# A change to a kernel

A Trainium2 kernel in raw Bass. Each change is traced through the code before it is run; then its result is given, and at the end why.

## The inputs

From the reference program:

~~~python
kernel_name = 'mk_sandwich_d1_jaxref_r8_dd99a0'
~~~

The reference program's inputs, by name, type and shape:

~~~text
L0_attn_hidden_states: float32 [16, 512, 128]
L0_attn_Wq: float32 [128, 1024]
L0_attn_Wk: float32 [128, 256]
L0_attn_Wv: float32 [128, 256]
L0_attn_Wo: float32 [1024, 128]
L0_attn_Wg1: float32 [128, 16]
L0_attn_Wg2: float32 [16, 256]
L0_attn_bg2: float32 [256]
L0_attn_g_norm_weight: float32 [64]
L0_ffn_router_w: float32 [8, 128]
L0_ffn_router_b: float32 [8]
L0_ffn_gate_w: float32 [8, 512, 128]
L0_ffn_up_w: float32 [8, 512, 128]
L0_ffn_down_w: float32 [8, 128, 512]
~~~

## The kernel

This version passes the check below. Parts that the changes do not touch are left out, as marked.

~~~python
from contextlib import ExitStack
import numpy as np
import concourse.bass as bass
from concourse import mybir
P = 128
F32 = mybir.dt.float32
U32 = mybir.dt.uint32
I32 = mybir.dt.int32
BF16 = mybir.dt.bfloat16
ALU = mybir.AluOpType
ACT = mybir.ActivationFunctionType
LOG_EXP = "natural_log_exp_and_others"
SILU = "silu_and_others"
AX = mybir.AxisListType.X
D = 64
C = 64
HID = 128
LOW = 16
PAIRS = 2
R = 4
E = 8
FF = 512
FB = FF // P
ROWS = 256
XW = HID + 2
NORM_EPS = 1e-6
LN_EPS = 1e-5
GATE_NORMALIZER = 16.0
C_IDENT, C_MASK, C_TRI, C_IOTA, C_SCAN = 0, 128, 192, 320, 328
C_EPS_HEAD, C_EPS_LN = C_SCAN + 1024, C_SCAN + 1025
C_BASE = C_SCAN + 1026
C_ONES = C_BASE + 8
C_GOAL = C_ONES + 8
C_PAD = C_GOAL + 8
PAD_ROWS = 6
TJ = 8
C_END = C_PAD + PAD_ROWS
def build(nc, x, wq, wk, wv, wo, wg1, wg2, bg2, gnorm, rw, rb, wgate, wup, wdown, consts, out):
    S, L, _ = x.shape
    NC = L // C
    NT = L // P
    T = S * L
    CAP = T + ROWS
    TILES = 2 * T // ROWS + E
    TC = T // P // TJ
    ctx = ExitStack()
    with ctx:
        def sb(name, shape, dt=F32):
            return ctx.enter_context(nc.sbuf_tensor(name, shape, dt))
        def ps(name, shape):
            return ctx.enter_context(nc.psum_tensor(name, shape, F32))
        def sem(name):
            return ctx.enter_context(nc.semaphore(name))
        xs_dram = nc.dram_tensor("expert_rows", (E * CAP + ROWS, XW), F32).ap()
        ys_dram = nc.dram_tensor("expert_out", (2 * T + ROWS, HID), F32).ap()
        x1_dram = nc.dram_tensor("after_attention", (T, HID), F32).ap()
# ... lines 57 to 72 left out
        ident = cst[:, C_IDENT:C_IDENT + P]
# ... lines 74 to 84 left out
        arena = sb("arena", [P, TC, TJ, HID])
        flat = arena[:].rearrange("p n j h -> p (n j h)")
        def gate_view(n):
            return flat[:, n * PAIRS * L:(n + 1) * PAIRS * L].rearrange("p (a l) -> p a l", a=PAIRS)
# ... lines 89 to 110 left out
        x1n = sb("x1n", [P, 2, NT, XW])
# ... lines 112 to 115 left out
        top_f = sb("top_f", [P, NT, 8])
        pick = sb("pick", [P, 2, NT, E])
        both = sb("both", [P, NT, E], BF16)
# ... lines 119 to 122 left out
        rowi = sb("rowi", [P, 2, NT], U32)
        diff = sb("diff", [P, NT])
        ediff = sb("ediff", [P, NT])
        den = sb("den", [P, NT])
        gts = sb("gts", [P, 2, NT])
        goal = sb("goal", [P, 2, NT])
        cnt = sb("cnt", [P, E])
        cnt_i = sb("cnt_i", [P, E], I32)
        til_i = sb("til_i", [P, E], I32)
        til = sb("til", [P, E])
        cum = sb("cum", [P, E])
        cum_i = sb("cum_i", [P, E], U32)
        end_i = sb("end_i", [P, E], U32)
        xt = sb("xt", [P, 2, XW])
        tail_next = sb("tail_next", [P, 2, 2])
        tail = sb("tail", [P, 2, 2])
        xtT = sb("xtT", [P, ROWS])
        y = sb("y", [P, 2, HID])
        sil = kJ[:].rearrange("p n a j -> p (n a j)")[:, 0:FB * ROWS].rearrange("p (f n) -> p f n", f=FB)
        hT = vJ[:].rearrange("p n a j -> p (n a j)")[:, 0:FB * ROWS].rearrange("p (f n) -> p f n", f=FB)
        tst = sb("tst", [P, TJ, 6])
        tmv = sb("tmv", [P, 2, TJ, 2])
        tln = sb("tln", [P, 2, TJ])
        trs = sb("trs", [P, 2, TJ])
        toff = sb("toff", [P, 2, TJ])
        W = TJ * HID
        def pieces(*homes):
            return [home[:, k * W:(k + 1) * W] for home in homes for k in range(home.shape[1] // W)]
        ya = pieces(qT[:].rearrange("p a n r c -> p (a n r c)"), kT[:].rearrange("p a n j -> p (a n j)"),
                    S_mid[:].rearrange("p n a j -> p (n a j)"))
        yb = pieces(wgate_sb[:].rearrange("p e f -> p (e f)"), wup_sb[:].rearrange("p e f -> p (e f)"))
        pA = [ps(f"pA{n}", [P, PAIRS, R * C]) for n in range(2)]
        pO = [ps(f"pO{n}", [P, 4, P]) for n in range(2)]
        pJ = [ps(f"pJ{n}", [P, 512]) for n in range(2)]
        pT = ps("pT", [P, 512])
        pW = ps("pW", [P, 512])
        four = [pA[0][:].rearrange("p a c -> p (a c)"), pA[1][:].rearrange("p a c -> p (a c)"), pJ[0][:], pJ[1][:]]
        key_bank = [pO[0][:].rearrange("p k v -> p (k v)"), pO[1][:].rearrange("p k v -> p (k v)"), pT[:]]
        key_bank.append(key_bank[0])
        def query_turn(n):
            b = n if n < 2 else 1 + n // 2 if n % 2 else None
            return b if b is not None and b < PAIRS * R else None
        def state_turn(n):
            c = n // 2 - 1 if n % 2 == 0 and n >= 2 else None
            return c
        block = ctx.enter_context(nc.Block())
        tail_ready = sem("tail_ready")
        goal_ready = sem("goal_ready")
        copied = sem("copied")
        tail_next_ready = sem("tail_next_ready")
        tail_kept = sem("tail_kept")
        y_free = sem("y_free")
        c_in = [sem(f"c_in{n}") for n in range(TC)]
        x1_back = sem("x1_back")
        c_off = sem("c_off")
        settled = sem("settled")
        rows_free = sem("rows_free")
        vJ_zero = sem("vJ_zero")
        weights_in = sem("weights_in")
# ... lines 182 to 265 left out
        xt_ready = sem("xt_ready")
# ... lines 267 to 271 left out
        y_out = sem("y_out")
        c_sum = sem("c_sum")
        c_stat = sem("c_stat")
        c_lnv = sem("c_lnv")
        c_rstd = sem("c_rstd")
        c_norm = sem("c_norm")
        c_res = sem("c_res")
        c_out = sem("c_out")
        FIRST = 1
        def at_start(j):
            return isinstance(j, int) and j == 0
        def settle(eng):
            eng.sem_inc(settled, 1)
        xv = x.rearrange("s (t p) h -> s p t h", p=P)
        x1v = x1_dram.rearrange("(s t p) h -> s p t h", p=P, t=NT)
        def seq(v, i):
            return v[bass.ds(i, 1)].rearrange("a p t h -> p (a t) h")
        def wide(ap, *shape):
            return ap.to_broadcast(list(shape))
        WEIGHTS = [(wq_sb, wq), (wk_sb, wk), (wv_sb, wv), (wo_sb, wo), (wg1_sb, wg1), (wg2_sb, wg2),
                   (bg2_sb, bg2), (gn_sb, gnorm), (rw_sb, rw), (rb_sb, rb.to_broadcast([P, E])), (cst, consts)]
        BIG = [(wgate_sb, wgate), (wup_sb, wup), (wdown_sb, wdown)]
        @block.sync
        def _(sp):
# ... lines 296 to 329 left out
            def load_rows(first):
                sp.dma_start(xt[:], xs_dram[bass.ds(first, ROWS)].rearrange("(t p) h -> p t h", p=P))\
                  .then_inc(xt_in, 16)
            def load_tile(e, t):
                sp.wait_ge(xt_psum, FIRST + t)
                settle(sp)
                sp.wait_ge(tail_next_ready, FIRST + t)
                settle(sp)
                if e == 0:
                    load_rows(t * ROWS)
                else:
                    load_rows(nc.s_assert_within(
                        (t - ends[e - 1]) * ROWS + e * CAP, min_val=e * CAP, max_val=(e + 1) * CAP - ROWS,
                        skip_runtime_bounds_check_because="tile t of expert e lies in its own rows"))
# ... lines 344 to 348 left out
            settle(sp)
            sp.wait_ge(tail_next_ready, FIRST + total)
            settle(sp)
            load_rows(E * CAP)
            sp.wait_ge(xt_in, total * 16 + 16)
            settle(sp)
            sp.wait_ge(y_out, total * 32)
            settle(sp)
            ysum = ys_dram[0:2 * T].rearrange("(k p n m) h -> k n p (m h)", k=2, p=P, m=TJ)
            ob = out.rearrange("s l h -> (s l) h").rearrange("(p n m) h -> n p (m h)", p=P, m=TJ)
            for n in range(TC):
                sp.dma_start(ya[n], ysum[0, n]).then_inc(c_in[n], 16)
                sp.dma_start(yb[n], ysum[1, n]).then_inc(c_in[n], 16)
            for n in range(TC):
                sp.wait_ge(c_res, n + 1)
                sp.dma_start(ob[n], ya[n]).then_inc(c_out, 16)
            sp.wait_ge(c_out, TC * 16)
        @block.tensor
        def _(pe):
            mm, tr = nc.tensor.matmul, nc.tensor.transpose
            def norm_transposes(j):
                pe.wait_ge(xn_ready, j * NT + NT)
                if not at_start(j):
                    pe.wait_ge(x1nT_ready, FIRST + j - 1)
                for t in range(NT):
                    last = tr(pW[:, t * P:(t + 1) * P], xn[:, t, :], ident)
                last.then_inc(xnT_psum, 1)
            def gate_weights():
                mm(pT[:, 0:PAIRS * P], wg1_sb[:], wg2_sb[:].rearrange("k p j -> k (p j)"), start=True, stop=True)\
                    .then_inc(w12_psum, 1)
            def gate_logits(j, p, routed=False):
                if p == 0:
                    pe.wait_ge(xnT_ready, j + 1)
                elif routed:
                    pe.wait_ge(base_ready, FIRST + j - 1)
                mm(pJ[p][:], w12_sb[:, p, :], xnT[:], start=True, stop=True).then_inc(z_psum, 1)
            def project_keys(j):
                pe.wait_ge(relz_ready, j * 2 + 2)
                for p in range(PAIRS):
                    mm(pJ[p][:], wk_sb[:, p, :], xnT[:], start=True, stop=True).then_inc(k_psum, 1)
            def project_values(j):
                if not at_start(j):
                    pe.wait_ge(a_ready, j * NC)
                for g in range(NT // 2):
                    for t in range(2):
                        last = mm(pA[g][:, t, :], xnT[:, (2 * g + t) * P:(2 * g + t + 1) * P], wv_sb[:],
                                  start=True, stop=True)
                    last.then_inc(v_psum, 1)
# ... lines 397 to 428 left out
            def scores(i, c):
                pe.wait_ge(q_ready, i * 8 + 8)
                if c >= 2:
                    pe.wait_ge(a_ready, i * NC + c - 1)
                for p in range(PAIRS):
                    last = mm(pA[c % 2][:, p, :], kT[:, p, c, :],
                              qT[:, p, c, :, :].rearrange("p r c -> p (r c)"), start=True, stop=True)
                last.then_inc(a_psum, 1)
# ... lines 437 to 452 left out
            def out_transposes(i, c):
                pe.wait_ge(on_ready, i * NC + c + 1)
                if c > 0:
                    pe.wait_ge(ot_ready, i * NC + c)
                for k in range(4):
                    last = tr(pT[:, k * P:(k + 1) * P], on[:, c % 2, k, :], ident)
                last.then_inc(ot_psum, 1)
# ... lines 460 to 493 left out
            def router_transposes(i):
                pe.wait_ge(x1n_ready, FIRST + i * NT + NT)
                for t in range(NT):
                    last = tr(pW[:, t * P:(t + 1) * P], x1n[:, 0, t, 0:HID], ident)
                last.then_inc(x1nT_psum, 1)
            def logits(i):
                pe.wait_ge(x1nT_ready, FIRST + i + 1)
                for t in range(NT):
                    last = mm(pJ[1][:, t * E:(t + 1) * E], x1nT[:, t, :], rw_sb[:], start=True, stop=True)
                last.then_inc(logit_psum, 1)
            def ranks(i):
                pe.wait_ge(both_ready, i + 1)
                for t in range(NT + 1):
                    o = pJ[1][:, t * E:(t + 1) * E]
                    for u in range(min(t, NT)):
                        last = mm(o, ones[:], both[:, u, :], start=(u == 0), stop=(t == NT and u == NT - 1))
                    if t < NT:
                        last = mm(o, tri[:], both[:, t, :], start=(t == 0), stop=True)
                last.then_inc(rank_psum, 1)
# ... lines 513 to 523 left out
            def turn(i, routed):
                chunks(i, True, routed)
                project_keys(i + 1)
                out_transposes(i, NC - 1)
                project_values(i + 1)
                key_transposes(i + 1)
                merge_heads(i, NT - 1, True)
                project_queries_and_states(i + 1)
# ... lines 532 to 541 left out
            def rows_transposed(t):
                pe.wait_ge(xt_in, t * 16 + 16)
                for k in range(2):
                    last = tr(pT[:, k * P:(k + 1) * P], xt[:, k, 0:HID], ident)
                last.then_inc(xt_psum, 1)
            pe.wait_ge(tail_in, 16 * len(BIG))
            pe.wait_ge(counts_ready, 1)
# ... lines 549 to 553 left out
            for e in range(E):
                with pe.Fori(0 if e == 0 else ends[e - 1], ends[e]) as t:
                    pe.wait_ge(xt_ready, t + 1)
                    for f in range(FB):
                        pe.wait_ge(h_ready, FIRST + t * FB)
                        mm(bank[f][:, 0:ROWS], wgate_sb[:, e, f * P:(f + 1) * P], xtT[:], start=True, stop=True)
                        mm(bank[f][:, ROWS:2 * ROWS], wup_sb[:, e, f * P:(f + 1) * P], xtT[:],
                           start=True, stop=True).then_inc(up_psum, 1)
                    rows_transposed(t + 1)
                    pe.wait_ge(y_ready, FIRST + t * 2)
                    for f in range(FB):
                        pe.wait_ge(h_ready, FIRST + t * FB + f + 1)
                        for k in range(2):
                            last = mm(ybank[k], hT[:, f, k * P:(k + 1) * P], wdown_sb[:, e, f, :],
                                      start=(f == 0), stop=(f == FB - 1))
                    last.then_inc(y_psum, 1)
            for n in range(TC):
                pe.wait_ge(c_in[n], 32)
                if n == 0:
                    pe.wait_ge(h_ready, FIRST + ends[E - 1] * FB)
                    pe.wait_ge(y_ready, FIRST + ends[E - 1] * 2)
                elif n >= 2:
                    pe.wait_ge(c_norm, (n - 1) * TJ)
                for half in range(2):
                    cols = slice(half * W // 2, half * W // 2 + W // 2)
                    mm(bank[n % 2 * 2 + half], ident, ya[n][:, cols], start=True, stop=False)
                    last = mm(bank[n % 2 * 2 + half], ident, yb[n][:, cols], start=False, stop=True)
                last.then_inc(c_sum, 1)
        @block.scalar
        def _(act):
            a = nc.scalar.activation
            def eps(col):
                return cst[:, col:col + 1]
            def norm_rstd(j):
                act.wait_ge(xn_stat, j * 2 * NT + 2 * NT)
                a(lnv[:, 0, :], mv[:, 0, :, 1], ACT.Ln, bias=eps(C_EPS_LN)).then_inc(xn_lnv, 1)
                act.wait_ge(xn_lnv, j + 1)
                a(rstd[:, 0, :], lnv[:, 0, :], ACT.Exp, scale=-0.5).then_inc(xn_rstd, 1)
            def norm_T(j):
                act.wait_ge(xnT_psum, j + 1)
                a(xnT[:], pW[:], ACT.Copy).then_inc(xnT_ready, 1)
            def gates(j, p):
                if not at_start(j):
                    act.wait_ge(run_ready, j * 2 - 1 + p)
                act.wait_ge(z_psum, j * 2 + p + 1)
                a(absz[:, p, :], pJ[p][:], ACT.Abs, bias=bg2_sb[:, p:p + 1]).then_inc(absz_ready, 1)
                a(relz[:, p, :], pJ[p][:], ACT.Relu, scale=-1.0, bias=nbg2_sb[:, p:p + 1])\
                    .then_inc(relz_ready, 1)
            def gate_logs(j, p):
                act.wait_ge(absz_ready, j * 2 + p + 1)
                a(absz[:, p, :], absz[:, p, :], ACT.Exp, scale=-1.0).then_inc(ez_ready, 1)
                act.wait_ge(ez_ready, j * 2 + p + 1)
                a(absz[:, p, :], absz[:, p, :], ACT.Ln, bias=1.0).then_inc(lz_ready, 1)
            def decays(j, p):
                act.wait_ge(rel_ready, j * 2 + p + 1)
                a(shrink[:, p, :], rel[:, p, :], ACT.Exp, scale=1.0 / GATE_NORMALIZER).then_inc(decay_ready, 1)
                a(grow[:, p, :], rel[:, p, :], ACT.Exp, scale=-1.0 / GATE_NORMALIZER).then_inc(decay_ready, 1)
            def steps_of(j):
                act.wait_ge(steplog_ready, j + 1)
                a(step[:, :, 0:NC - 1], step_log[:, :, 0:NC - 1], ACT.Exp,
                  scale=-1.0 / GATE_NORMALIZER).then_inc(step_ready, 1)
            def values(j):
                for g in range(NT // 2):
                    act.wait_ge(v_psum, j * 2 + g + 1)
                    tiles = vJ[:, 4 * g:4 * g + 4, :, :].rearrange("p (t o) q d -> p t o q d", o=2)
                    for odd in range(2):
                        came = slice(odd * C, odd * C + C)
                        for half in range(2):
                            goes = slice(half * D, half * D + D)
                            a(tiles[goes, :, odd, :, half * D:half * D + D],
                              pA[g][came, :, :].rearrange("p t (q h d) -> p t q h d", h=2, d=D)[:, :, :, half, :],
                              ACT.Copy).then_inc(v_ready, 1)
            def keys(j):
                for g in range(NC // 2):
                    act.wait_ge(kJ_psum, j * 4 + g + 1)
                    n = min(2, NC - 1 - 2 * g)
                    a(kJ[:, 2 * g:2 * g + n, :, :].rearrange("p c q j -> p (c q j)"), key_bank[g][:, 0:n * 2 * P],
                      ACT.Copy).then_inc(kJ_ready, 1)
            def head_norm(i, c):
                act.wait_ge(o_psum, i * NC + c + 1)
                a(sq[:, c % 2, :], pO[c % 2][:].rearrange("p k v -> p (k v)"), ACT.Square)\
                    .then_inc(sq_ready, 1)
                if c > 0:
                    out_T(i, c - 1)
                act.wait_ge(ss_ready, i * NC + c + 1)
                a(lnss[:, c % 2, :], ss[:, c % 2, :], ACT.Ln, scale=1.0 / D, bias=eps(C_EPS_HEAD))\
                    .then_inc(lnss_ready, 1)
                act.wait_ge(lnss_ready, i * NC + c + 1)
                a(rs[:, c % 2, :], lnss[:, c % 2, :], ACT.Exp, scale=-0.5).then_inc(rs_ready, 1)
            def out_T(i, c):
                act.wait_ge(ot_psum, i * NC + c + 1)
                a(oT[:, (c // 2) % 2, :, c % 2, :], pT[:].rearrange("p (b c) -> p b c", c=C), ACT.Copy,
                  scale=gn_sb[:, 0:1]).then_inc(ot_ready, 1)
            def merged_rstd(i, t):
                act.wait_ge(w_stat, (i * NT + t) * 2 + 2)
                a(lnv[:, 1, t:t + 1], mv[:, 1, t, 1:2], ACT.Ln, bias=eps(C_EPS_LN)).then_inc(w_lnv, 1)
                act.wait_ge(w_lnv, i * NT + t + 1)
                a(rstd[:, 1, t:t + 1], lnv[:, 1, t:t + 1], ACT.Exp, scale=-0.5).then_inc(w_rstd, 1)
# ... lines 652 to 675 left out
            def router_rstd(i):
                act.wait_ge(r_aggr, i * NT + NT)
                a(lnv[:, 2, :], mv[:, 2, :, 1], ACT.Ln, bias=eps(C_EPS_LN)).then_inc(r_lnv, 1)
                act.wait_ge(r_lnv, i + 1)
                a(rstd[:, 2, :], lnv[:, 2, :], ACT.Exp, scale=-0.5).then_inc(r_rstd, 1)
            def router_T(i):
                act.wait_ge(x1nT_psum, i + 1)
                a(x1nT[:].rearrange("p t j -> p (t j)"), pW[:], ACT.Copy).then_inc(x1nT_ready, 1)
# ... lines 684 to 697 left out
            def turn(i, routed):
                chunks(i, True, routed)
                out_T(i, NC - 1)
                values(i + 1)
                keys(i + 1)
                merged_rstd(i, NT - 1)
# ... lines 704 to 720 left out
            act.wait_ge(xt_psum, FIRST + 1)
            a(xtT[:], pT[:, 0:ROWS], ACT.Copy).then_inc(xt_ready, 1)
            def tile(t):
                for f in range(FB):
                    act.wait_ge(up_psum, t * FB + f + 1)
                    act.wait_ge(h_ready, FIRST + t * FB)
                    a(sil[:, f, :], bank[f][:, 0:ROWS], ACT.Silu).then_inc(silu_ready, 1)
                act.wait_ge(xt_psum, FIRST + t + 2)
                a(xtT[:], pT[:, 0:ROWS], ACT.Copy).then_inc(xt_ready, 1)
                act.wait_ge(y_psum, FIRST + t + 1)
                act.wait_ge(y_free, FIRST + t)
                act.wait_ge(tail_kept, FIRST + t + 1)
                for k in range(2):
                    a(y[:, k, :], pO[k][:, 0, :], ACT.Copy, scale=tail[:, k, 0:1]).then_inc(y_ready, 1)
            x1b = x1_dram.rearrange("(p n j) h -> n p j h", p=P, j=TJ)
            act.wait_ge(x1_out, FIRST + 16 * S)
            for n in range(TC):
                tile(n)
                act.dma_start(arena[:, n, :, :], x1b[n]).then_inc(x1_back, 16)
            with act.Fori(TC, total) as t:
                tile(t)
            act.preload_act_table_set(LOG_EXP)
            for n in range(TC):
                act.wait_ge(c_stat, (n + 1) * 2 * TJ)
                a(tln[:, n % 2, :], tmv[:, n % 2, :, 1], ACT.Ln, bias=eps(C_EPS_LN)).then_inc(c_lnv, 1)
                act.wait_ge(c_lnv, n + 1)
                a(trs[:, n % 2, :], tln[:, n % 2, :], ACT.Exp, scale=-0.5).then_inc(c_rstd, 1)
                act.wait_ge(c_off, n + 1)
                for j in range(TJ):
                    a(ya[n][:, j * HID:(j + 1) * HID], bank[n % 2 * 2 + j // NT][:, j % NT * HID:(j % NT + 1) * HID],
                      ACT.Identity, scale=trs[:, n % 2, j:j + 1], bias=toff[:, n % 2, j:j + 1]).then_inc(c_norm, 1)
        @block.vector
        def _(dve):
            v = nc.vector
            def norm_stats(j):
                dve.wait_ge(xa_in, j * 16 + 16)
                for t in range(NT):
                    v.bn_stats(st[:, 0, t, :], xa[:, t, :]).then_inc(xn_stat, 1)
                dve.wait_ge(xn_stat, j * 2 * NT + NT)
                settle(dve)
                for t in range(NT):
                    v.bn_aggr(mv[:, 0, t, :], st[:, 0, t, :]).then_inc(xn_stat, 1)
            def norm_apply(j):
                dve.wait_ge(xn_rstd, j + 1)
                for t in range(NT):
                    v.tensor_scalar(xn[:, t, :], xa[:, t, :], mv[:, 0, t, 0:1], rstd[:, 0, t:t + 1],
                                    ALU.subtract, ALU.mult).then_inc(xn_ready, 1)
            def gate_sums(j, p):
                dve.wait_ge(lz_ready, j * 2 + p + 1)
                dve.wait_ge(relz_ready, j * 2 + p + 1)
                v.tensor_tensor(relz[:, p, :], relz[:, p, :], absz[:, p, :], ALU.add).then_inc(gate_ready, 1)
                dve.wait_ge(gate_ready, j * 2 + p + 1)
                v.tensor_tensor_scan(run[:, p, :], in_chunk[:, 0:L], relz[:, p, :], 0.0, ALU.mult, ALU.add)\
                    .then_inc(run_ready, 1)
            def gate_relative(j, p):
                dve.wait_ge(run_ready, j * 2 + p + 1)
                mid = C // 2 - 1
                r3 = run[:, p, :].rearrange("p (n c) -> p n c", c=C)
                v.tensor_tensor(rel[:, p, :].rearrange("p (n c) -> p n c", c=C), r3,
                                wide(r3[:, :, mid:mid + 1], P, NC, C), ALU.subtract).then_inc(rel_ready, 1)
            def gate_steps(j):
                dve.wait_ge(rel_ready, j * 2 + 2)
                mid = C // 2 - 1
                rn = run[:].rearrange("p a (n c) -> p a n c", c=C)
                ln = rel[:].rearrange("p a (n c) -> p a n c", c=C)
                v.tensor_tensor(step_log[:, :, 0:NC - 1], ln[:, :, 0:NC - 1, C - 1], rn[:, :, 1:NC, mid], ALU.add)\
                    .then_inc(steplog_ready, 1)
            def keys(j):
                for p in range(PAIRS):
                    dve.wait_ge(decay_ready, j * 4 + 2 * p + 1)
                    dve.wait_ge(k_psum, j * 2 + p + 1)
                    for half in range(2):
                        rows = slice(half * D, half * D + D)
                        v.scalar_tensor_tensor(
                            out=kT[rows, p, :, half * C:half * C + C],
                            in0=pJ[p][rows, :].rearrange("p (n c) -> p n c", c=C), scalar=0.0,
                            in1=shrink[rows, p, :].rearrange("p (n c) -> p n c", c=C),
                            op0=ALU.max, op1=ALU.mult).then_inc(k_ready, 1)
            def query(j, b):
                dve.wait_ge(decay_ready, j * 4 + 4)
                dve.wait_ge(q_psum, j * 8 + b + 1)
                v.scalar_tensor_tensor(
                    out=qT[:, b // R, :, b % R, :], in0=four[b % 4].rearrange("p (n c) -> p n c", c=C),
                    scalar=0.0, in1=grow[:, b // R, :].rearrange("p (n c) -> p n c", c=C),
                    op0=ALU.max, op1=ALU.mult).then_inc(q_ready, 1)
# ... lines 806 to 819 left out
            def queries_and_states(j, merging):
                for n in range(2 * PAIRS * R):
                    if query_turn(n) is not None:
                        query(j, query_turn(n))
                    if state_turn(n) is not None:
                        state(j, state_turn(n))
                    if n == 1 and merging is not None:
                        merged(merging, NT - 1)
            def mask(i, c):
                dve.wait_ge(a_psum, i * NC + c + 1)
                v.tensor_tensor(
                    aT[:, c % 2, :, :].rearrange("p a (r c) -> p (a r) c", c=C),
                    pA[c % 2][:].rearrange("p a (r c) -> p (a r) c", c=C),
                    wide(causal.unsqueeze(1), P, PAIRS * R, C), ALU.mult).then_inc(a_ready, 1)
            def head_norm(i, c):
                if c + 1 < NC:
                    mask(i, c + 1)
                dve.wait_ge(sq_ready, i * NC + c + 1)
                v.tensor_reduce(ss[:, c % 2, :], sq[:, c % 2, :].rearrange("p (n d) -> p n d", d=D), AX, ALU.add)\
                    .then_inc(ss_ready, 1)
                dve.wait_ge(rs_ready, i * NC + c + 1)
                v.tensor_tensor(
                    on[:, c % 2, :, :].rearrange("p k (h d) -> p (k h) d", d=D),
                    pO[c % 2][:].rearrange("p k (h d) -> p (k h) d", d=D),
                    wide(rs[:, c % 2, :].unsqueeze(2), P, 8, D), ALU.mult).then_inc(on_ready, 1)
            def merged(i, t):
                n = i * NT + t
                dve.wait_ge(w_psum, n + 1)
                v.bn_stats(st[:, 1, t, :], pW[:, 0:HID]).then_inc(w_stat, 1)
                dve.wait_ge(w_stat, n * 2 + 1)
                settle(dve)
                v.bn_aggr(mv[:, 1, t, :], st[:, 1, t, :]).then_inc(w_stat, 1)
                dve.wait_ge(w_rstd, n + 1)
                dve.wait_ge(x1_ready, FIRST + i * NT)
                v.tensor_scalar(an[:, t, :], pW[:, 0:HID], mv[:, 1, t, 0:1], rstd[:, 1, t:t + 1],
                                ALU.subtract, ALU.mult).then_inc(an_ready, 1)
# ... lines 856 to 885 left out
            def router_stats(i):
                dve.wait_ge(x1_ready, FIRST + i * NT + NT)
                for t in range(NT):
                    v.bn_stats(st[:, 2, t, :], x1[:, t, :]).then_inc(r_stat, 1)
                dve.wait_ge(r_stat, i * NT + NT)
                settle(dve)
                for t in range(NT):
                    v.bn_aggr(mv[:, 2, t, :], st[:, 2, t, :]).then_inc(r_aggr, 1)
            def router_norm(i):
                dve.wait_ge(r_rstd, i + 1)
                dve.wait_ge(rows_free, FIRST + i)
                for t in range(NT):
                    v.tensor_scalar(x1n[:, 0, t, 0:HID], x1[:, t, :], mv[:, 2, t, 0:1], rstd[:, 2, t:t + 1],
                                    ALU.subtract, ALU.mult).then_inc(x1n_ready, 1)
            def choose(i):
                dve.wait_ge(logit_psum, i + 1)
                v.tensor_tensor(logit[:], pJ[1][:, 0:NT * E].rearrange("p (t e) -> p t e", e=E),
                                wide(rb_sb[:].unsqueeze(1), P, NT, E), ALU.add).then_inc(logit_ready, 1)
                dve.wait_ge(logit_ready, i + 1)
                settle(dve)
# ... lines 906 to 909 left out
                for t in range(NT):
                    v.max_index(top_i[:, t, :], top[:, t, :], logit[:, t, :]).then_inc(topi_ready, 1)
                v.tensor_tensor(diff[:], top[:, :, 1], top[:, :, 0], ALU.subtract).then_inc(diff_ready, 1)
                dve.wait_ge(topi_ready, i * NT + NT)
                v.tensor_copy(top_f[:], top_i[:]).then_inc(topf_ready, 1)
                dve.wait_ge(topf_ready, i + 1)
                for k in range(2):
                    v.tensor_tensor(pick[:, k, :, :], wide(iota8.unsqueeze(1), P, NT, E),
                                    wide(top_f[:, :, k:k + 1], P, NT, E), ALU.is_equal).then_inc(pick_ready, 1)
                dve.wait_ge(pick_ready, i * 2 + 2)
                v.tensor_tensor(both[:], pick[:, 0, :, :], pick[:, 1, :, :], ALU.add).then_inc(both_ready, 1)
            def weigh(i):
                dve.wait_ge(ediff_ready, i + 1)
                v.tensor_scalar(den[:], ediff[:], 1.0, None, ALU.add).then_inc(den_ready, 1)
                dve.wait_ge(den_ready, i + 1)
                v.reciprocal(gts[:, 0, :], den[:]).then_inc(g1_ready, 1)
                dve.wait_ge(g1_ready, i + 1)
                v.tensor_tensor(gts[:, 1, :], gts[:, 0, :], ediff[:], ALU.mult).then_inc(g2_ready, 1)
                dve.wait_ge(g2_ready, i + 1)
                v.tensor_copy(x1n[:, :, :, HID], gts[:]).then_inc(tail_ready, 1)
                v.tensor_copy(x1n[:].bitcast(U32)[:, :, :, HID + 1], goal[:]).then_inc(tail_ready, 1)
                dve.wait_ge(tail_ready, i * 2 + 2)
                v.tensor_scalar(goal[:], goal[:], float(L), None, ALU.add).then_inc(goal_ready, 1)
            def places(i):
                dve.wait_ge(rank_psum, i + 1)
                dve.wait_ge(base_ready, FIRST + i)
                v.tensor_tensor(place[:], pJ[1][:, 0:NT * E].rearrange("p (t e) -> p t e", e=E),
                                wide(base[:].unsqueeze(1), P, NT, E), ALU.add).then_inc(place_ready, 1)
                dve.wait_ge(place_ready, i + 1)
                v.tensor_tensor(base[:], base[:], pJ[1][:, NT * E:(NT + 1) * E], ALU.add).then_inc(base_ready, 1)
                v.tensor_tensor(placed[:], pick[:], wide(place[:].unsqueeze(1), P, 2, NT, E), ALU.mult)\
                    .then_inc(placed_ready, 1)
                dve.wait_ge(placed_ready, i + 1)
                v.tensor_reduce(rowf[:], placed[:], AX, ALU.add).then_inc(rowf_ready, 1)
                dve.wait_ge(rowf_ready, i + 1)
                v.tensor_copy(rowi[:], rowf[:]).then_inc(rowi_ready, 1)
# ... lines 946 to 948 left out
            v.tensor_copy(base[:], cst[:, C_BASE:C_BASE + E]).then_inc(const_made, 1)
            v.tensor_copy(goal[:].rearrange("p k t -> p (k t)"), cst[:, C_GOAL:C_GOAL + 8]).then_inc(const_made, 1)
            v.memset(zeros[:], 0.0).then_inc(const_made, 1)
            v.memset(kT[:], 0.0).then_inc(const_made, 1)
            v.tensor_scalar(nbg2_sb[:], bg2_sb[:], -1.0, None, ALU.mult).then_inc(const_made, 1)
            dve.wait_ge(const_made, 7)
            v.tensor_copy(zeros[:].bitcast(U32)[:, :, HID + 1], cst[:, C_PAD:C_PAD + PAD_ROWS]).then_inc(const_made, 1)
# ... lines 956 to 966 left out
            def turn(i, routed):
                chunks(i, True, routed)
                keys(i + 1)
                queries_and_states(i + 1, i)
# ... lines 971 to 981 left out
            def link(ins):
                steps[0] += 1
                ins.then_inc(dve_step, 1)
                dve.wait_ge(dve_step, steps[0])
# ... lines 986 to 995 left out
            dve.wait_ge(xt_in, 16)
            v.tensor_copy(tail_next[:].bitcast(U32), xt[:, :, HID:XW].bitcast(U32)).then_inc(tail_next_ready, 1)
            total = dve.value_load(cum_i[0:1, E - 1:E], min_val=E, max_val=TILES)
            bank = [pA[0][:].rearrange("p a c -> p (a c)"), pA[1][:].rearrange("p a c -> p (a c)"),
                    pJ[0][:], pJ[1][:]]
            with dve.Fori(0, total) as t:
# ... lines 1002 to 1008 left out
                dve.wait_ge(tail_next_ready, FIRST + t + 1)
                v.tensor_copy(tail[:].bitcast(U32), tail_next[:].bitcast(U32)).then_inc(tail_kept, 1)
                dve.wait_ge(tail_kept, FIRST + t + 1)
                dve.wait_ge(xt_in, t * 16 + 32)
                v.tensor_copy(tail_next[:].bitcast(U32), xt[:, :, HID:XW].bitcast(U32)).then_inc(tail_next_ready, 1)
            def row_stats(n):
                dve.wait_ge(c_sum, n + 1)
                for j in range(TJ):
                    v.bn_stats(tst[:, j, :], bank[n % 2 * 2 + j // NT][:, j % NT * HID:(j % NT + 1) * HID])\
                        .then_inc(c_stat, 1)
                dve.wait_ge(c_stat, n * 2 * TJ + TJ)
                for j in range(TJ):
                    v.bn_aggr(tmv[:, n % 2, j, :], tst[:, j, :]).then_inc(c_stat, 1)
            def residuals(n):
                dve.wait_ge(c_norm, (n + 1) * TJ)
                v.tensor_tensor(ya[n], ya[n], arena[:, n, :, :].rearrange("p j h -> p (j h)"), ALU.add)\
                    .then_inc(c_res, 1)
            row_stats(0)
            for n in range(TC):
                dve.wait_ge(c_rstd, n + 1)
                v.scalar_tensor_tensor(out=toff[:, n % 2, :], in0=tmv[:, n % 2, :, 0], scalar=-1.0,
                                       in1=trs[:, n % 2, :], op0=ALU.mult, op1=ALU.mult).then_inc(c_off, 1)
                if n + 1 < TC:
                    row_stats(n + 1)
                if n == 0:
                    dve.wait_ge(x1_back, 16 * TC)
                else:
                    residuals(n - 1)
            residuals(TC - 1)
        @block.gpsimd
        def _(pool):
            g = nc.gpsimd
            def mids(j, merging=None):
                pool.wait_ge(step_ready, j + 1)
                settle(pool)
                for c in range(NC - 1):
                    pool.wait_ge(raw_ready, j * (NC - 1) + c + 1)
                    settle(pool)
                    g.tensor_tensor(S_mid[:, c + 1, :, :], S_raw[:, c % 2, :, :],
                                    wide(step[:, :, c:c + 1], P, PAIRS, P), ALU.mult).then_inc(mid_ready, 1)
                    if c == 1 and merging is not None:
                        residual(merging, NT - 1)
            def residual(i, t):
# ... lines 1052 to 1055 left out
                if t == 0:
# ... lines 1057 to 1059 left out
                    settle(pool)
                g.tensor_tensor(x1[:, t, :], an[:, t, :], xr[:, t, :], ALU.add).then_inc(x1_ready, 1)
            def copy_rows(i):
                pool.wait_ge(x1n_ready, FIRST + i * NT + NT)
                settle(pool)
                g.tensor_copy(x1n[:, 1, :, 0:HID], x1n[:, 0, :, 0:HID]).then_inc(copied, 1)
                pool.wait_ge(copied, i + 1)
                settle(pool)
            def scatter(i):
                pool.wait_ge(tail_ready, i * 2 + 2)
                settle(pool)
                pool.wait_ge(rowi_ready, i + 1)
                settle(pool)
                for t in range(NT):
                    for k in range(2):
                        g.indirect_dma_start(out=xs_dram, in_=x1n[:, k, t, :], in_offset=None,
                                             out_offset=bass.IndirectOffsetOnAxis(ap=rowi[:, k, t:t + 1], axis=0))\
                            .then_inc(scattered, 16)
            def scattered_all(i):
                pool.wait_ge(scattered, (i + 1) * (16 * 2 * NT))
                pool.sem_inc(rows_free, 1)
            g.memset(vJ[:], 0.0).then_inc(vJ_zero, 1)
            mids(0)
            def turn(i, routed):
                if routed:
                    copy_rows(i - 1)
                residual(i, 0)
                if routed:
                    scatter(i - 1)
                for t in range(1, NT - 1):
                    residual(i, t)
                if routed:
                    scattered_all(i - 1)
# ... lines 1093 to 1104 left out
            with pool.Fori(0, total) as t:
                pool.wait_ge(y_ready, FIRST + t * 2 + 2)
                settle(pool)
                for k in range(2):
                    g.indirect_dma_start(
                        out=ys_dram, in_=y[:, k, :], in_offset=None,
                        out_offset=bass.IndirectOffsetOnAxis(ap=tail[:, k, 1:2].bitcast(U32), axis=0))\
                        .then_inc(y_out, 16)
                pool.wait_ge(y_out, t * 32 + 32)
                pool.sem_inc(y_free, 1)
def kernel(**inputs):
    import concourse.bacc as _bacc
    from concourse.bass_utils import run_bass_kernel_spmd as _run
    g = {n.removeprefix("L0_"): np.asarray(a) for n, a in inputs.items()}
    x = np.ascontiguousarray(g["attn_hidden_states"])
    cap = x.shape[0] * x.shape[1] + ROWS
    c = np.zeros((P, C_END), np.float32)
    c[:, C_IDENT:C_IDENT + P] = np.eye(P)
    c[:, C_MASK:C_MASK + C] = np.tile(np.triu(np.ones((C, C))), (2, 1))
    c[:, C_TRI:C_TRI + P] = np.triu(np.ones((P, P)), 1)
    c[:, C_IOTA:C_IOTA + E] = np.arange(E)
    c[:, C_SCAN:C_SCAN + 1024] = np.arange(1024) % C != 0
    c[:, C_EPS_HEAD] = D * NORM_EPS
    c[:, C_EPS_LN] = LN_EPS
    c[:, C_BASE:C_BASE + E] = np.arange(E) * cap
    c[:, C_ONES:C_ONES + E] = 1
    tokens = x.shape[0] * x.shape[1]
    c[:, C_GOAL:C_GOAL + 8] = np.arange(P)[:, None] + (np.arange(2)[:, None] * tokens + np.arange(4) * P).reshape(8)
    c[:, C_PAD:C_PAD + PAD_ROWS] = 2 * tokens + np.arange(P * PAD_ROWS).reshape(P, PAD_ROWS) % ROWS
    arrays = {
        "x": x,
        "wq": g["attn_Wq"].reshape(HID, PAIRS, 2, R, D).transpose(0, 1, 3, 2, 4).reshape(HID, PAIRS, R, P),
        "wk": g["attn_Wk"].reshape(HID, PAIRS, P),
        "wv": g["attn_Wv"],
        "wo": g["attn_Wo"].reshape(PAIRS, 2, R, D, HID).transpose(1, 3, 0, 2, 4).reshape(P, PAIRS * R, HID),
        "wg1": g["attn_Wg1"].T,
        "wg2": g["attn_Wg2"].reshape(LOW, PAIRS, P),
        "bg2": g["attn_bg2"].reshape(PAIRS, P).T,
        "gnorm": np.concatenate([g["attn_g_norm_weight"]] * 2).reshape(P, 1),
        "rw": g["ffn_router_w"].T,
        "rb": g["ffn_router_b"].reshape(1, E),
        "wgate": g["ffn_gate_w"].transpose(2, 0, 1),
        "wup": g["ffn_up_w"].transpose(2, 0, 1),
        "wdown": g["ffn_down_w"].reshape(E, HID, FB, P).transpose(3, 0, 2, 1),
        "consts": c,
    }
    arrays = {n: np.ascontiguousarray(a) for n, a in arrays.items()}
    nc = _bacc.Bacc("TRN2", target_bir_lowering=False, num_devices=1)
    args = [nc.dram_tensor(n, a.shape, F32, kind="ExternalInput").ap() for n, a in arrays.items()]
    out = nc.dram_tensor("out", x.shape, F32, kind="ExternalOutput").ap()
    build(nc, *args, out)
    r = _run(nc, [arrays], core_ids=[0])
    return r.results[0]["out"]
~~~

## The check

Each version is built for the chip and then run in the instruction-level simulator with its race detector on. The run must end, and the outputs must be finite and agree with the reference within bounds. A version can fail by a data race, a semaphore race, a deadlock, NaN or inf, wrong values, a read of memory that it has not written, or a refusal by the build. The simulator fills memory that was never written with NaN and refuses most reads of bytes that still belong to an earlier tile.

## Change 1, to the kernel above

~~~diff
--- before.py
+++ after.py
@@ -34,6 +34,8 @@
 C_PAD = C_GOAL + 8
 PAD_ROWS = 6
 TJ = 8
+DEEP = 4
+ACT_TILES = 6
 C_END = C_PAD + PAD_ROWS
 def build(nc, x, wq, wk, wv, wo, wg1, wg2, bg2, gnorm, rw, rb, wgate, wup, wdown, consts, out):
     S, L, _ = x.shape
@@ -126,6 +128,7 @@
         den = sb("den", [P, NT])
         gts = sb("gts", [P, 2, NT])
         goal = sb("goal", [P, 2, NT])
+        later = sb("later", [P, 2, NT])
         cnt = sb("cnt", [P, E])
         cnt_i = sb("cnt_i", [P, E], I32)
         til_i = sb("til_i", [P, E], I32)
@@ -140,11 +143,12 @@
         y = sb("y", [P, 2, HID])
         sil = kJ[:].rearrange("p n a j -> p (n a j)")[:, 0:FB * ROWS].rearrange("p (f n) -> p f n", f=FB)
         hT = vJ[:].rearrange("p n a j -> p (n a j)")[:, 0:FB * ROWS].rearrange("p (f n) -> p f n", f=FB)
-        tst = sb("tst", [P, TJ, 6])
-        tmv = sb("tmv", [P, 2, TJ, 2])
+        tst = sb("tst", [P, 2, TJ, 6])
+        tmv = sb("tmv", [P, DEEP, TJ, 2])
         tln = sb("tln", [P, 2, TJ])
-        trs = sb("trs", [P, 2, TJ])
-        toff = sb("toff", [P, 2, TJ])
+        trs = sb("trs", [P, DEEP, TJ])
+        tmr = sb("tmr", [P, 2, TJ])
+        toff = sb("toff", [P, DEEP, TJ])
         W = TJ * HID
         def pieces(*homes):
             return [home[:, k * W:(k + 1) * W] for home in homes for k in range(home.shape[1] // W)]
@@ -156,6 +160,10 @@
         pJ = [ps(f"pJ{n}", [P, 512]) for n in range(2)]
         pT = ps("pT", [P, 512])
         pW = ps("pW", [P, 512])
+        eight = [pA[0][:].rearrange("p a c -> p (a c)"), pA[1][:].rearrange("p a c -> p (a c)"), pJ[0][:], pJ[1][:],
+                 pW[:], pT[:], pO[0][:].rearrange("p k v -> p (k v)"), pO[1][:].rearrange("p k v -> p (k v)")]
+        def sum_of(n, j):
+            return eight[n % DEEP * 2 + j // NT][:, j % NT * HID:(j % NT + 1) * HID]
         four = [pA[0][:].rearrange("p a c -> p (a c)"), pA[1][:].rearrange("p a c -> p (a c)"), pJ[0][:], pJ[1][:]]
         key_bank = [pO[0][:].rearrange("p k v -> p (k v)"), pO[1][:].rearrange("p k v -> p (k v)"), pT[:]]
         key_bank.append(key_bank[0])
@@ -172,7 +180,12 @@
         tail_next_ready = sem("tail_next_ready")
         tail_kept = sem("tail_kept")
         y_free = sem("y_free")
-        c_in = [sem(f"c_in{n}") for n in range(TC)]
+        a_in = [sem(f"a_in{n}") for n in range(TC)]
+        b_in = [sem(f"b_in{n}") for n in range(TC)]
+        later_ready = sem("later_ready")
+        c_mr = sem("c_mr")
+        c_last = sem("c_last")
+        c_norm_v = sem("c_norm_v")
         x1_back = sem("x1_back")
         c_off = sem("c_off")
         settled = sem("settled")
@@ -352,15 +365,21 @@
             load_rows(E * CAP)
             sp.wait_ge(xt_in, total * 16 + 16)
             settle(sp)
+            ysum = ys_dram[0:2 * T].rearrange("(k p n m) h -> k n p (m h)", k=2, p=P, m=TJ)
+            ob = out.rearrange("s l h -> (s l) h").rearrange("(p n m) h -> n p (m h)", p=P, m=TJ)
+            sp.wait_ge(y_out, ends[E - 2] * 32)
+            settle(sp)
+            for n in range(TC):
+                sp.dma_start(ya[n], ysum[0, n]).then_inc(a_in[n], 16)
             sp.wait_ge(y_out, total * 32)
             settle(sp)
-            ysum = ys_dram[0:2 * T].rearrange("(k p n m) h -> k n p (m h)", k=2, p=P, m=TJ)
-            ob = out.rearrange("s l h -> (s l) h").rearrange("(p n m) h -> n p (m h)", p=P, m=TJ)
             for n in range(TC):
-                sp.dma_start(ya[n], ysum[0, n]).then_inc(c_in[n], 16)
-                sp.dma_start(yb[n], ysum[1, n]).then_inc(c_in[n], 16)
+                sp.dma_start(yb[n], ysum[1, n]).then_inc(b_in[n], 16)
             for n in range(TC):
-                sp.wait_ge(c_res, n + 1)
+                if n < TC - 1:
+                    sp.wait_ge(c_res, 2 * n + 2)
+                else:
+                    sp.wait_ge(c_last, 2)
                 sp.dma_start(ob[n], ya[n]).then_inc(c_out, 16)
             sp.wait_ge(c_out, TC * 16)
         @block.tensor
@@ -567,18 +586,32 @@
                             last = mm(ybank[k], hT[:, f, k * P:(k + 1) * P], wdown_sb[:, e, f, :],
                                       start=(f == 0), stop=(f == FB - 1))
                     last.then_inc(y_psum, 1)
-            for n in range(TC):
-                pe.wait_ge(c_in[n], 32)
+            halves = [slice(0, W // 2), slice(W // 2, W)]
+            def lower_experts(n):
+                pe.wait_ge(a_in[n], 16)
                 if n == 0:
                     pe.wait_ge(h_ready, FIRST + ends[E - 1] * FB)
+                elif n == 2:
+                    pe.wait_ge(xt_ready, ends[E - 1] + 1)
+                elif n == 3:
                     pe.wait_ge(y_ready, FIRST + ends[E - 1] * 2)
-                elif n >= 2:
-                    pe.wait_ge(c_norm, (n - 1) * TJ)
+                elif n >= DEEP:
+                    pe.wait_ge(c_norm, (n - DEEP + 1) * ACT_TILES)
+                    pe.wait_ge(c_norm_v, (n - DEEP + 1) * (TJ - ACT_TILES))
                 for half in range(2):
-                    cols = slice(half * W // 2, half * W // 2 + W // 2)
-                    mm(bank[n % 2 * 2 + half], ident, ya[n][:, cols], start=True, stop=False)
-                    last = mm(bank[n % 2 * 2 + half], ident, yb[n][:, cols], start=False, stop=True)
-                last.then_inc(c_sum, 1)
+                    mm(eight[n % DEEP * 2 + half], ident, ya[n][:, halves[half]], start=True, stop=False)
+            def upper_experts(n):
+                pe.wait_ge(b_in[n], 16)
+                for half in range(2):
+                    mm(eight[n % DEEP * 2 + half], ident, yb[n][:, halves[half]], start=False, stop=True)\
+                        .then_inc(c_sum, 1)
+            for n in range(DEEP):
+                lower_experts(n)
+            for n in range(DEEP):
+                upper_experts(n)
+            for n in range(DEEP, TC):
+                lower_experts(n)
+                upper_experts(n)
         @block.scalar
         def _(act):
             a = nc.scalar.activation
@@ -740,15 +773,22 @@
             with act.Fori(TC, total) as t:
                 tile(t)
             act.preload_act_table_set(LOG_EXP)
+            def row_rstd(n):
+                act.wait_ge(c_stat, (n + 1) * 2 * TJ)
+                a(tln[:, n % 2, :], tmv[:, n % DEEP, :, 1], ACT.Ln, bias=eps(C_EPS_LN)).then_inc(c_lnv, 1)
+                act.wait_ge(c_lnv, n + 1)
+                if n >= DEEP:
+                    act.wait_ge(c_norm_v, (n - DEEP + 1) * (TJ - ACT_TILES))
+                a(trs[:, n % DEEP, :], tln[:, n % 2, :], ACT.Exp, scale=-0.5).then_inc(c_rstd, 1)
+            row_rstd(0)
             for n in range(TC):
-                act.wait_ge(c_stat, (n + 1) * 2 * TJ)
-                a(tln[:, n % 2, :], tmv[:, n % 2, :, 1], ACT.Ln, bias=eps(C_EPS_LN)).then_inc(c_lnv, 1)
-                act.wait_ge(c_lnv, n + 1)
-                a(trs[:, n % 2, :], tln[:, n % 2, :], ACT.Exp, scale=-0.5).then_inc(c_rstd, 1)
+                if n + 1 < TC:
+                    row_rstd(n + 1)
                 act.wait_ge(c_off, n + 1)
-                for j in range(TJ):
-                    a(ya[n][:, j * HID:(j + 1) * HID], bank[n % 2 * 2 + j // NT][:, j % NT * HID:(j % NT + 1) * HID],
-                      ACT.Identity, scale=trs[:, n % 2, j:j + 1], bias=toff[:, n % 2, j:j + 1]).then_inc(c_norm, 1)
+                for j in range(ACT_TILES):
+                    a(ya[n][:, j * HID:(j + 1) * HID], sum_of(n, j),
+                      ACT.Identity, scale=trs[:, n % DEEP, j:j + 1], bias=toff[:, n % DEEP, j:j + 1])\
+                        .then_inc(c_norm, 1)
         @block.vector
         def _(dve):
             v = nc.vector
@@ -914,6 +954,9 @@
                 v.tensor_copy(top_f[:], top_i[:]).then_inc(topf_ready, 1)
                 dve.wait_ge(topf_ready, i + 1)
                 for k in range(2):
+                    v.tensor_tensor(later[:, k, :], top_f[:, :, k], top_f[:, :, 1 - k], ALU.is_gt)\
+                        .then_inc(later_ready, 1)
+                for k in range(2):
                     v.tensor_tensor(pick[:, k, :, :], wide(iota8.unsqueeze(1), P, NT, E),
                                     wide(top_f[:, :, k:k + 1], P, NT, E), ALU.is_equal).then_inc(pick_ready, 1)
                 dve.wait_ge(pick_ready, i * 2 + 2)
@@ -927,7 +970,9 @@
                 v.tensor_tensor(gts[:, 1, :], gts[:, 0, :], ediff[:], ALU.mult).then_inc(g2_ready, 1)
                 dve.wait_ge(g2_ready, i + 1)
                 v.tensor_copy(x1n[:, :, :, HID], gts[:]).then_inc(tail_ready, 1)
-                v.tensor_copy(x1n[:].bitcast(U32)[:, :, :, HID + 1], goal[:]).then_inc(tail_ready, 1)
+                dve.wait_ge(later_ready, i * 2 + 2)
+                v.scalar_tensor_tensor(out=x1n[:].bitcast(U32)[:, :, :, HID + 1], in0=later[:], scalar=float(T),
+                                       in1=goal[:], op0=ALU.mult, op1=ALU.add).then_inc(tail_ready, 1)
                 dve.wait_ge(tail_ready, i * 2 + 2)
                 v.tensor_scalar(goal[:], goal[:], float(L), None, ALU.add).then_inc(goal_ready, 1)
             def places(i):
@@ -1012,29 +1057,33 @@
                 dve.wait_ge(xt_in, t * 16 + 32)
                 v.tensor_copy(tail_next[:].bitcast(U32), xt[:, :, HID:XW].bitcast(U32)).then_inc(tail_next_ready, 1)
             def row_stats(n):
-                dve.wait_ge(c_sum, n + 1)
+                for half in range(2):
+                    dve.wait_ge(c_sum, 2 * n + half + 1)
+                    for j in range(half * NT, half * NT + NT):
+                        v.bn_stats(tst[:, n % 2, j, :], sum_of(n, j)).then_inc(c_stat, 1)
+                dve.wait_ge(c_stat, n * 2 * TJ + TJ)
+                if n >= DEEP:
+                    dve.wait_ge(c_off, n - DEEP + 1)
                 for j in range(TJ):
-                    v.bn_stats(tst[:, j, :], bank[n % 2 * 2 + j // NT][:, j % NT * HID:(j % NT + 1) * HID])\
-                        .then_inc(c_stat, 1)
-                dve.wait_ge(c_stat, n * 2 * TJ + TJ)
-                for j in range(TJ):
-                    v.bn_aggr(tmv[:, n % 2, j, :], tst[:, j, :]).then_inc(c_stat, 1)
-            def residuals(n):
-                dve.wait_ge(c_norm, (n + 1) * TJ)
-                v.tensor_tensor(ya[n], ya[n], arena[:, n, :, :].rearrange("p j h -> p (j h)"), ALU.add)\
-                    .then_inc(c_res, 1)
+                    v.bn_aggr(tmv[:, n % DEEP, j, :], tst[:, n % 2, j, :]).then_inc(c_stat, 1)
+            def normalise(n):
+                dve.wait_ge(c_rstd, n + 1)
+                for j in range(ACT_TILES, TJ):
+                    v.tensor_scalar(ya[n][:, j * HID:(j + 1) * HID], sum_of(n, j), tmv[:, n % DEEP, j, 0:1],
+                                    trs[:, n % DEEP, j:j + 1], ALU.subtract, ALU.mult).then_inc(c_norm_v, 1)
             row_stats(0)
             for n in range(TC):
-                dve.wait_ge(c_rstd, n + 1)
-                v.scalar_tensor_tensor(out=toff[:, n % 2, :], in0=tmv[:, n % 2, :, 0], scalar=-1.0,
-                                       in1=trs[:, n % 2, :], op0=ALU.mult, op1=ALU.mult).then_inc(c_off, 1)
                 if n + 1 < TC:
                     row_stats(n + 1)
-                if n == 0:
-                    dve.wait_ge(x1_back, 16 * TC)
-                else:
-                    residuals(n - 1)
-            residuals(TC - 1)
+                normalise(n)
+            n = TC - 1
+            dve.wait_ge(x1_back, 16 * TC)
+            rest = arena[:, n, :, :].rearrange("p j h -> p (j h)")
+            for half in range(2):
+                cols = slice(half * W // 2, half * W // 2 + W // 2)
+                dve.wait_ge(c_norm, n * ACT_TILES + (NT if half == 0 else ACT_TILES))
+                dve.wait_ge(c_norm_v, (n + 1) * (TJ - ACT_TILES))
+                v.tensor_tensor(ya[n][:, cols], ya[n][:, cols], rest[:, cols], ALU.add).then_inc(c_last, 1)
         @block.gpsimd
         def _(pool):
             g = nc.gpsimd
@@ -1112,6 +1161,34 @@
                         .then_inc(y_out, 16)
                 pool.wait_ge(y_out, t * 32 + 32)
                 pool.sem_inc(y_free, 1)
+            def offsets(n):
+                pool.wait_ge(c_rstd, n + 1)
+                settle(pool)
+                if n >= DEEP:
+                    pool.wait_ge(c_norm, (n - DEEP + 1) * ACT_TILES)
+                    settle(pool)
+                g.tensor_tensor(tmr[:, n % 2, :], tmv[:, n % DEEP, :, 0], trs[:, n % DEEP, :], ALU.mult)\
+                    .then_inc(c_mr, 1)
+                pool.wait_ge(c_mr, n + 1)
+                settle(pool)
+                g.tensor_scalar(toff[:, n % DEEP, :], tmr[:, n % 2, :], -1.0, None, ALU.mult).then_inc(c_off, 1)
+            def residuals(n):
+                for half in range(2):
+                    cols = slice(half * W // 2, half * W // 2 + W // 2)
+                    pool.wait_ge(c_norm, n * ACT_TILES + (NT if half == 0 else ACT_TILES))
+                    settle(pool)
+                    if half == 1:
+                        pool.wait_ge(c_norm_v, (n + 1) * (TJ - ACT_TILES))
+                        settle(pool)
+                    g.tensor_tensor(ya[n][:, cols], ya[n][:, cols],
+                                    arena[:, n, :, :].rearrange("p j h -> p (j h)")[:, cols], ALU.add)\
+                        .then_inc(c_res, 1)
+            pool.wait_ge(x1_back, 16 * TC)
+            settle(pool)
+            offsets(0)
+            for n in range(TC - 1):
+                offsets(n + 1)
+                residuals(n)
 def kernel(**inputs):
     import concourse.bacc as _bacc
     from concourse.bass_utils import run_bass_kernel_spmd as _run
@@ -1129,7 +1206,7 @@
     c[:, C_BASE:C_BASE + E] = np.arange(E) * cap
     c[:, C_ONES:C_ONES + E] = 1
     tokens = x.shape[0] * x.shape[1]
-    c[:, C_GOAL:C_GOAL + 8] = np.arange(P)[:, None] + (np.arange(2)[:, None] * tokens + np.arange(4) * P).reshape(8)
+    c[:, C_GOAL:C_GOAL + 8] = np.arange(P)[:, None] + np.tile(np.arange(4) * P, 2)
     c[:, C_PAD:C_PAD + PAD_ROWS] = 2 * tokens + np.arange(P * PAD_ROWS).reshape(P, PAD_ROWS) % ROWS
     arrays = {
         "x": x,
~~~

### Trace

1. The diff in order.
 - Constants `DEEP = 4` and `ACT_TILES = 6`.
 - Buffer `later`. `tst` gets 2 slots; `tmv`, `trs` and `toff` get 4; `tmr` is new.
 - `eight` and `sum_of` name all eight PSUM banks.
 - Semaphores `a_in` and `b_in` replace `c_in`; `later_ready`, `c_mr`, `c_last`, `c_norm_v` are new.
 - SP loads `ya` after expert E-2 and `yb` after all experts.
 - PE splits the sum into `lower_experts` and `upper_experts`.
 - ACT gets `row_rstd` one piece ahead and normalises j = 0..5.
 - DVE computes `later`, a new goal, stats, and normalises j = 6, 7. It adds only the last residual.
 - Pool gets `offsets` and the other residuals. `C_GOAL` loses its k*tokens term.

2. Sizes. `xnT` feeds a 512-wide bank as four tiles, so NT = 4, L = 512, NC = 8, W = 1024. `ya` has 4 + 2 + 2 = 8 pieces and `yb` has 8, so TC is at most 8. The SBUF growth is about half a KiB; the total cannot be formed.

3. Does the new goal still name each row once? For token r, goal is r, and `later[:, k]` is 1 when `top_f` of k exceeds the other choice. One k therefore writes row r and the other T + r. The gate travels in the same x1n[k] row, and the sum of the two rows is symmetric. Pads start at 2T as before. The host array is [P,1] + [8], the right shape. All values stay exact in fp32.

4. Is `later` ordered? It is written after `topf_ready`, and `weigh` waits for `later_ready` i*2+2. The next `choose` follows `tail_ready` i*2+2, awaited on DVE, so its reader has finished. The `goal` update follows that wait too.

5. Can SP read rows 0..T-1 early? A row below T comes from the smaller expert index, at most E-2. SP waits for `y_out` at `ends[E - 2] * 32`. Pool waits for both scatters of each tile before the next, so this count means those tiles have landed. Expert E-1 writes only rows from T up. The passing code already has two scatters into `ys_dram` in flight with distinct rows. `ya` homes are qT, kT and S_mid; `sil` and `hT` use kJ and vJ. `value_load` gives `ends[E - 2]` a minimum of E-1 tiles, so the wait lies behind attention. `yb` still waits for all tiles before overwriting gate and up weights.

6. PE banks: n=0 takes pA0/pA1, n=1 pJ0/pJ1, n=2 pW/pT, n=3 pO0/pO1. The final `h_ready` frees the first four; `xt_ready` total+1 covers the last pT copy; `y_ready` FIRST+2*total covers pO. pW was last used before routing ended; its PE-side chain runs through `x1nT_ready`. Each bank has one start=True matmul followed by one start=False, with no other group in between, so no has_written bits are lost. At n=4 PE waits for `c_norm` 6 and `c_norm_v` 2; at n=7, 24 and 8. These cover piece n-4.

7. Stats counters. `c_sum` gives 2 per piece: waits are 1,2 for n=0 and 15,16 for n=7. `c_stat` gives 16 per piece, with the middle wait at n*16+8. Reusing `tst[n%2]` follows the previous stats wait, which includes aggregation n-2. `tmv[n%4]` at n=4 waits for `c_off` 1; the DVE reader of piece 0 is behind `c_norm_v` through PE and `c_sum`.

8. ACT slots. Ln(n+1) writes `tln[(n+1)%2]`; its old reader is Exp(n-1). The preceding iteration waited for `c_off` n, which pool gives after `c_rstd` n, so that Exp is complete. Exp(4) writes `trs[0]` after `c_norm_v` 2; ACT's own old reads are covered through PE's `c_norm` wait and `c_stat`; pool's through `c_off`.

9. Pool slots. `tmr[n%2]`: before offsets(2), residuals(0) waits for `c_norm` 4, which needs `c_off` 1, so the old read has ended. `toff[0]` at n=4 waits for `c_norm` 6. Operands are all in SBUF, as pool needs. Residual half 0 waits for n*6+4, half 1 for n*6+6 and `c_norm_v` 2(n+1). SP's `c_res` 2n+2 and `c_last` 2 match.

10. Is there a cycle? ACT needs stats n+1 before normalising n. PE for n+1 needs only normalised pieces up to n-3, and DVE stats need `c_off` for n-3. At n=3, piece 4 needs piece 0 normalised, which happened three trips earlier. No cycle appears.

11. Do ACT and DVE meet in a PSUM bank? `sum_of(n, j)` uses bank index n%4*2 + j//4. For n=0, ACT reads j=4,5 from `eight[1]`, pA1, columns 0..255. DVE's `normalise(0)` reads j=6,7 from the same `eight[1]`, columns 256..511. Both cover all 128 partitions.

12. What orders them? `normalise(n)` waits only for `c_rstd` n+1. ACT waits for `c_off` n+1, which pool produces from `c_rstd` and its own `c_mr`. Neither waits for the other: `c_norm` is not awaited in `normalise`, and `c_norm_v` is awaited by ACT only for piece n-4. For n=0, DVE does its two reads after row_stats(1), while ACT proceeds after `c_stat` 32 and `c_off` 1. The pair is unordered. For n=7 there is no row_stats in front of `normalise(7)`, and the same pair meets at `eight[7]`, pO1.

13. Do disjoint columns or two reads excuse it? The Trainium skill's PSUM page says a ScalarE read with a VectorE read in one bank and quadrant collides, even at disjoint columns, and asks for guarding by bank and quadrant. The old tail kept this rule: ACT alone normalised piece n, while DVE's row_stats(n+1) read the other pair of banks. Stats of piece n itself still precede `c_rstd`, so only the 6/2 split breaks it.

14. Weighing. Values, counts, slots and liveness hold on the printed lines. The one fault is the unordered ACT and DVE reads of the odd bank of each piece, first at pA1 for n=0. Both are reads, so a checker that demands a write would let it through; that is the main doubt. The forecast is a bank conflict.

Verdict before the run: it fails with a data race (chance of passing: 45 in 100).

### Result

The version failed with a data race.

~~~text
PsumBankConflict: PSUM bank conflict (core 0): Activation READ(pA1) and the earlier DVE READ(pA1) both use PSUM bank 1, partitions 0-31, and nothing orders them: the earlier instruction is DVE instruction #2365 and engine Activation is only synchronized with DVE instructions through #2363.
Prior Instruction I-3972 : DVE TensorScalarPtr out=[dt.float32@qT_set+896:[[4096, 128], [1, 128]]] in=[dt.float32@pA1_set+384:[[512, 128], [1, 128]], dt.float32@tmv_set+14:[[64, 128], [1, 1]], dt.float32@trs_set+7:[[32, 128], [1, 1]]] op0=AluOpType.subtract reverse0=False op1=AluOpType.mult reverse1=False apply_transpose=False is_tensor_scalar_addr=False is_scalar_tensor_tensor=False is_tensor_tensor_scan=False negate_second_output=False  update:S[c_norm_v]++1
Current Instruction I-2905 : ACT Activation out=[dt.float32@qT_set+512:[[4096, 128], [1, 128]]] in=[dt.float32@pA1_set:[[512, 128], [1, 128]], dt.float32@toff_set+4:[[32, 128], [1, 1]], dt.float32@trs_set+4:[[32, 128], [1, 1]], 0] func=ActivationFunctionType.Identity  update:S[c_norm]++1
~~~

## Trying a fix

Steps 11 and 12 found it: DVE's j=7 read (`pA1_set+384`, `tmv_set+14`, #2365) and ACT's j=4 read (`pA1_set`, `toff_set+4`) share bank 1. `ACT_TILES = 6` splits every odd bank. Setting it to NT's 4 separates them in every piece, without another wait.

~~~diff
--- before.py
+++ after.py
@@ -36,5 +36,5 @@
 TJ = 8
 DEEP = 4
-ACT_TILES = 6
+ACT_TILES = 4
 C_END = C_PAD + PAD_ROWS
 def build(nc, x, wq, wk, wv, wo, wg1, wg2, bg2, gnorm, rw, rb, wgate, wup, wdown, consts, out):
~~~

ACT now reads only the even bank of a piece and DVE's `normalise` only the odd one; the statistics of the next three pieces use other banks. Counts follow the constant: `c_norm` and `c_norm_v` each give 4 per piece, so residual waits n*4+4 and 4(n+1), and PE's 4 and 4 at n=4, are reachable and cover the slots. Buffers keep their sizes. The remaining doubt is a fault in later pieces that this stop hid. Chance of passing: 88 in 100.

The patched version passed the check.

The pass bears out the cause and the forecast, though the patched version was not run on a chip. The patch cures the fault: ACT normalises j = 0 to 3 and DVE j = 4 to 7, so the two normalising passes share no bank of a piece; DVE's statistics read both banks, but ACT waits for them through `c_stat`. The 6/2 share of the work is given up for 4/4. A wait on `c_norm` in `normalise` is another place to mend; it would keep 6/2 but give up overlap.

## Why change 1 failed

The rule is in the Trainium skill's PSUM page: a ScalarE read and a VectorE read that overlap in one bank and quadrant collide, disjoint columns included. Before the change one engine, ACT, normalised the whole piece, after DVE's statistics of it.

A chip is exposed too: if the reads overlap, it raises an error and the readers mostly get wrong data. The failing version was not run there.

The trace in hindsight. The trace's verdict was right. Steps 11 to 13 decided it and hold: the bank index, the missing wait in either direction, and the rule that two reads collide.

The result settles the doubt in step 14, whether a checker would pass two reads: it reports READ against READ.

Step 6 on the last users of pW and pO, and step 5 on attention being over, lean partly on left-out lines. The patched version keeps those parts unchanged and passed.

To carry over. When a change splits the evacuation of PSUM tiles between ScalarE and VectorE, compute the bank of each tile index on both sides of the split, and require an order between the engines wherever both sides touch one bank in the same 32-partition quadrant, even for reads of disjoint columns.
